# A change to a kernel

A Trainium2 kernel in raw Bass. Each change is traced through the code before it is run; then its result is given, and at the end why.

## The reference

~~~python
import numpy as np
import jax
import jax.numpy as jnp
def _softmax(x, axis=-1):
    return jax.nn.softmax(x, axis=axis)
def _gelu(x):
    return jax.nn.gelu(x, approximate=True)
def _silu(x):
    return jax.nn.silu(x)
def _sigmoid(x):
    return jax.nn.sigmoid(x)
def _layernorm(x, axis=-1, eps=1e-05):
    m = jnp.mean(x, axis=axis, keepdims=True)
    v = jnp.var(x, axis=axis, keepdims=True)
    return (x - m) / jnp.sqrt(v + eps)
def _scatter_add(tgt, idx, src, axis=0):
    return tgt.at[idx].add(src)
def _segment_sum(src, seg, n):
    return jax.ops.segment_sum(src, seg, n)
kernel_name = 'mk_seq_postln_d1_jaxref_r8_3449e5'
def setup_inputs(seed: int=0):
    np.random.seed(seed)
    _w = jnp.asarray
    def _L0_attn_setup():
        import jax, jax.numpy as jnp
        import numpy as np
        import math
        N_EMBD = 256
        N_HEAD = 16
        RATIO_KV = 4
        N_HEAD_KV = N_HEAD // RATIO_KV
        HEAD_DIM = N_EMBD // N_HEAD
        def alibi_slopes(n_heads):
            def pow2_slopes(n):
                start = 2 ** (-2 ** (-(math.log2(n) - 3)))
                return [start * start ** i for i in range(n)]
            if math.log2(n_heads).is_integer():
                return jnp.array(pow2_slopes(n_heads), dtype=jnp.float32)
            cp2 = 2 ** math.floor(math.log2(n_heads))
            base = pow2_slopes(cp2)
            if n_heads <= 2 * cp2:
                s = base + base[0::2]
            else:
                s = base + base[0::2] + base[1::2]
            return jnp.array(s[:n_heads], dtype=jnp.float32)
        key = jax.random.key(seed)
        ks = jax.random.split(key, 5)
        B, T = (4, 256)
        scale = 1.0 / math.sqrt(N_EMBD)
        x = jax.random.normal(ks[0], (B, T, N_EMBD), dtype=jnp.float32)
        Wq = jax.random.normal(ks[1], (N_EMBD, N_EMBD), dtype=jnp.float32) * scale
        Wk = jax.random.normal(ks[2], (N_EMBD, N_HEAD_KV * HEAD_DIM), dtype=jnp.float32) * scale
        Wv = jax.random.normal(ks[3], (N_EMBD, N_HEAD_KV * HEAD_DIM), dtype=jnp.float32) * scale
        Wo = jax.random.normal(ks[4], (N_EMBD, N_EMBD), dtype=jnp.float32) * scale
        return {'x': x, 'Wq': Wq, 'Wk': Wk, 'Wv': Wv, 'Wo': Wo}
    _L0_attn_in = _L0_attn_setup()
    def _L0_ffn_setup():
        import jax, jax.numpy as jnp
        import numpy as np
        E, H, I = (8, 256, 512)
        TOP_K = 1
        B, S = (1, 256)
        key = jax.random.key(seed)
        ks = jax.random.split(key, 7)
        std = 0.02
        return {'hidden_states': jax.random.normal(ks[0], (B, S, H), dtype=jnp.float32), 'router_w': jax.random.normal(ks[1], (E, H), dtype=jnp.float32) * std, 'gate_up_proj': jax.random.normal(ks[2], (E, H, 2 * I), dtype=jnp.float32) * std, 'down_proj': jax.random.normal(ks[3], (E, I, H), dtype=jnp.float32) * std, 'shared_gate_w': jax.random.normal(ks[4], (H, I), dtype=jnp.float32) * std, 'shared_up_w': jax.random.normal(ks[5], (H, I), dtype=jnp.float32) * std, 'shared_down_w': jax.random.normal(ks[6], (I, H), dtype=jnp.float32) * std}
    _L0_ffn_in = _L0_ffn_setup()
    _d = {'L0_attn_x': _L0_attn_in['x'], 'L0_attn_Wq': _L0_attn_in['Wq'], 'L0_attn_Wk': _L0_attn_in['Wk'], 'L0_attn_Wv': _L0_attn_in['Wv'], 'L0_attn_Wo': _L0_attn_in['Wo'], 'L0_ffn_router_w': _L0_ffn_in['router_w'], 'L0_ffn_gate_up_proj': _L0_ffn_in['gate_up_proj'], 'L0_ffn_down_proj': _L0_ffn_in['down_proj'], 'L0_ffn_shared_gate_w': _L0_ffn_in['shared_gate_w'], 'L0_ffn_shared_up_w': _L0_ffn_in['shared_up_w'], 'L0_ffn_shared_down_w': _L0_ffn_in['shared_down_w']}
    _x0 = _d['L0_attn_x']
    _d['L0_attn_x'] = jax.random.normal(jax.random.fold_in(jax.random.key(seed), 1), (2, 1024, 256), dtype=_x0.dtype)
    del _x0
    return _d
def reference(L0_attn_x, L0_attn_Wq, L0_attn_Wk, L0_attn_Wv, L0_attn_Wo, L0_ffn_router_w, L0_ffn_gate_up_proj, L0_ffn_down_proj, L0_ffn_shared_gate_w, L0_ffn_shared_up_w, L0_ffn_shared_down_w):
    def _L0_attn_ref(x, Wq, Wk, Wv, Wo):
        import jax, jax.numpy as jnp
        import numpy as np
        import math
        N_EMBD = 256
        N_HEAD = 16
        RATIO_KV = 4
        N_HEAD_KV = N_HEAD // RATIO_KV
        HEAD_DIM = N_EMBD // N_HEAD
        def alibi_slopes(n_heads):
            def pow2_slopes(n):
                start = 2 ** (-2 ** (-(math.log2(n) - 3)))
                return [start * start ** i for i in range(n)]
            if math.log2(n_heads).is_integer():
                return jnp.array(pow2_slopes(n_heads), dtype=jnp.float32)
            cp2 = 2 ** math.floor(math.log2(n_heads))
            base = pow2_slopes(cp2)
            if n_heads <= 2 * cp2:
                s = base + base[0::2]
            else:
                s = base + base[0::2] + base[1::2]
            return jnp.array(s[:n_heads], dtype=jnp.float32)
        B, T, C = x.shape
        rep = N_HEAD // N_HEAD_KV
        q = (x @ Wq).reshape(B, T, N_HEAD, HEAD_DIM).transpose(0, 2, 1, 3)
        k = (x @ Wk).reshape(B, T, N_HEAD_KV, HEAD_DIM).transpose(0, 2, 1, 3)
        v = (x @ Wv).reshape(B, T, N_HEAD_KV, HEAD_DIM).transpose(0, 2, 1, 3)
        k = jnp.repeat(k, rep, axis=1)
        v = jnp.repeat(v, rep, axis=1)
        scale = 1.0 / math.sqrt(HEAD_DIM)
        att = jnp.einsum('bhqd,bhkd->bhqk', q, k) * scale
        slopes = alibi_slopes(N_HEAD)
        pos = jnp.arange(T)
        rel = pos[None, :] - pos[:, None]
        alibi = slopes[:, None, None] * rel[None, :, :].astype(jnp.float32)
        alibi = jnp.repeat(alibi, rep, axis=0)[:N_HEAD]
        att = att + alibi[None]
        causal = jnp.triu(jnp.full((T, T), -jnp.inf, dtype=jnp.float32), k=1)
        att = att + causal[None, None]
        att = jax.nn.softmax(att.astype(jnp.float32), axis=-1).astype(q.dtype)
        y = jnp.einsum('bhqk,bhkd->bhqd', att, v)
        y = y.transpose(0, 2, 1, 3).reshape(B, T, C)
        return y @ Wo
    def _L0_ffn_ref(hidden_states, router_w, gate_up_proj, down_proj, shared_gate_w, shared_up_w, shared_down_w):
        import jax, jax.numpy as jnp
        import numpy as np
        E, H, I = (8, 256, 512)
        TOP_K = 1
        B, S = (1, 256)
        orig_shape = hidden_states.shape
        x = hidden_states.reshape(-1, H)
        T = x.shape[0]
        logits = x @ router_w.T
        top_vals, top_idx = jax.lax.top_k(logits, TOP_K)
        scores = jnp.full_like(logits, -jnp.inf)
        scores = scores.at[jnp.arange(T)[:, None], top_idx].set(top_vals)
        scores = jax.nn.sigmoid(scores.astype(jnp.float32)).astype(logits.dtype)
        xr = x[None, :, :] * scores.T[:, :, None]
        gate_up = jnp.einsum('eth,ehf->etf', xr, gate_up_proj)
        gate, up = jnp.split(gate_up, 2, axis=-1)
        routed = jnp.einsum('etf,efh->eth', up * jax.nn.silu(gate), down_proj)
        routed_sum = routed.sum(axis=0)
        shared = jax.nn.silu(x @ shared_gate_w) * (x @ shared_up_w) @ shared_down_w
        return (shared + routed_sum).reshape(orig_shape)
    x = L0_attn_x
    x = _layernorm(x + _L0_attn_ref(x, L0_attn_Wq, L0_attn_Wk, L0_attn_Wv, L0_attn_Wo), axis=-1)
    x = _layernorm(x + _L0_ffn_ref(x, L0_ffn_router_w, L0_ffn_gate_up_proj, L0_ffn_down_proj, L0_ffn_shared_gate_w, L0_ffn_shared_up_w, L0_ffn_shared_down_w), axis=-1)
    return x
_drawn_inputs = setup_inputs
def setup_inputs(seed=0):
    import zlib
    import numpy as np
    out = dict(_drawn_inputs(seed))
    spreads = {}
    factors = {'L0_ffn_router_w': 6.582,
     'L0_ffn_gate_up_proj': 6.186,
     'L0_ffn_down_proj': 6.175,
     'L0_ffn_shared_gate_w': 8.0,
     'L0_ffn_shared_up_w': 8.0,
     'L0_ffn_shared_down_w': 8.0}
    for name, (base, spread) in spreads.items():
        noise = np.random.default_rng([zlib.crc32(name.encode()), seed]).standard_normal(out[name].shape)
        drawn = base * np.exp(spread * noise) if base else spread * noise
        out[name] = jnp.asarray(drawn.astype(out[name].dtype))
    for name, factor in factors.items():
        out[name] = (out[name] * factor).astype(out[name].dtype)
    return out
~~~

## The kernel

This version passes the check below. Parts that the changes do not touch are left out, as marked.

~~~python
import concourse.bass as bass
from concourse import mybir
from contextlib import ExitStack
F32 = mybir.dt.float32
BF16 = mybir.dt.bfloat16
I32 = mybir.dt.int32
ALU = mybir.AluOpType
ACT = mybir.ActivationFunctionType
AX = mybir.AxisListType
P = 128
B, T, C = 2, 1024, 256
NTOK = B * T
NH, NG, D = 16, 4, 16
HG = NH // NG
NU = B * NG
E, H, I = 8, 256, 512
KC = C // P
NT = NTOK // P
CH = 512
NCH = NTOK // CH
TPC = CH // P
FC = I // P
NQ = T // P
M_ROWS, AL_ROWS = 3, 4
ROW0 = M_ROWS + AL_ROWS
Q_PART = (0, 0, 0, 1, 1, 2)
K_PART = (0, 1, 2, 0, 1, 0)
K_RUNS = ((0, 3), (3, 2), (5, 1))
KROWS = ROW0 + D * len(Q_PART)
SCALE = float(D) ** -0.5
EPS = 1e-5
MT = NTOK // P + E - 1
NZ = 4
VW = D + 1
VP = 32
STEP = 3
LOOPS = (NU - 2) // STEP
assert LOOPS * STEP == NU - 2
CF_ID, CF_SEL, CF_IOTA, CF_LE, CF_THR = 0, 128, 256, 264, 328
CF_J = CF_THR + NT
CF_TOK = CF_J + MT
CF_N = CF_TOK + NT
CB_ID, CB_MQK, CB_MKQ, CB_TRI, CB_ONE = 0, 128, 256, 768, 896
CB_N = 1024
def row_max_tiles():
    tiles = []
    for qi in range(NQ):
        w = min(qi + 1, 4) * P
        heads = [[0, 1, 2, 3]] if qi == 0 else [[0, 1], [2], [3]] if qi == 1 else [[h] for h in range(HG)]
        tiles += [(qi, hs[0], len(hs), 0, w, False) for hs in heads]
        if qi >= 4:
            w = (qi - 3) * P
            per = max(1, 4 * P // w) if w != 3 * P else 1
            tiles += [(qi, h, per, 4 * P, w, True) for h in range(0, HG, per)]
    return tiles
def prob_group(s):
    tiles = []
    for j in range(4):
        if s <= j:
            tiles.append((j, 0, j, s, s == 0, s == j))
        else:
            qi, i, at = NQ - 1 - j, s - j - 1, NQ - 2 - 2 * j
            kb = i if i < at else qi if i == at else i - 1
            tiles.append((j, 1, qi, kb, i == 0, s == GROUPS - 1))
    return tiles
def first_tiles(n):
    lots, i = len(JOBS) - FIRST_A, n - FIRST_A
    return range(i * (NA - 1) // lots, (i + 1) * (NA - 1) // lots)
JOBS = [(c, k) for c in (0, 1) for k in (0, 2)] + [(0, 1), (1, 1)] + [(c, k) for c in (2, 3) for k in (0, 2)] + [
    (2, 1), (3, 1)]
NJ = len(JOBS)
UNIT0_JOBS = 4
FIRST_A = 8
A_TILES = row_max_tiles()
NA = len(A_TILES) + 1
GROUPS = 9
SB = 3
LEAD, AHEAD = 2, 14
LONG, SHORT = "SMSMSMWMSM", "SMSMSMWMS"
ORDER = (SHORT, LONG) * 4 + (SHORT,)
assert NA % 2 == 0 and GROUPS % STEP == 0 and sum(o.count("M") for o in ORDER) == NA
def max_index(u, t, last=False):
    if t == NA - 1:
        return u * NA + NA - 1 if last else (u + 1) * NA + LEAD - 1
    if isinstance(u, int) and u == 0:
        return t
    return u * NA + (t - 1 if t < LEAD else t)
def max_stream(u):
    own = [(u, t) for t in range(NA - 1)]
    if u == 0:
        return own
    return own[:LEAD] + [(u - 1, NA - 1)] + own[LEAD:] + ([(u, NA - 1)] if u == NU - 1 else [])
def layer(nc, x_d, xT_d, wq_d, wk_d, wv_d, wo_d, rt_d, gu_d, dn_d, sg_d, su_d, sd_d, cf_d, cb_d, al_d, one_d, zero_d,
          out_d):
    with ExitStack() as ctx:
        def sb(name, shape, dt=F32):
            return ctx.enter_context(nc.sbuf_tensor(name, shape, dt))
        def sem(name):
            return ctx.enter_context(nc.semaphore(name))
        qparts_d = nc.dram_tensor("qparts", [3, NU * HG * D, T], BF16, kind="Internal").ap()
        kparts_d = nc.dram_tensor("kparts", [3, NU * D, T], BF16, kind="Internal").ap()
        yT_d = nc.dram_tensor("yT", [2, 4, VP, B * NH, P], F32, kind="Internal").ap()
        rden_d = nc.dram_tensor("rden", [B, 2, 4, NH, P], F32, kind="Internal").ap()
        xs_d = nc.dram_tensor("xs", [MT * P, C + 1], F32, kind="Internal").ap()
        acc_d = nc.dram_tensor("acc", [NTOK + NZ, C], F32, kind="Internal").ap()
        ps = ctx.enter_context(nc.psum_tensor("ps", [P, 8, 512], F32))
        wgu = sb("wgu", [P, E * KC * 2 * I])
        qk_or_dn = sb("qk_or_dn", [P, E * FC * H])
        qk16 = qk_or_dn[:, :].bitcast(BF16)
        Q6 = [qk16[:, i * HG * T:(i + 1) * HG * T].rearrange("p (h t) -> p h t", h=HG) for i in range(STEP)]
        k_at = STEP * HG * T
        K6 = [qk16[:, k_at + i * T:k_at + (i + 1) * T] for i in range(STEP)]
        wdn = qk_or_dn
        wsg = sb("wsg", [P, KC, I])
        wsu = sb("wsu", [P, KC, I])
        wsd = sb("wsd", [P, FC, H])
        x_all = sb("x_all", [P, NT, C])
        probs = sb("probs", [P, 3 * 4, 512])
        pr2 = probs[:, :, :].rearrange("p a b -> p (a b)")
        xTc = pr2[:, 0:NCH * KC * CH].rearrange("p (c k t) -> p c k t", c=NCH, k=KC)
        x1T = pr2[:, 0:KC * NTOK].rearrange("p (k t) -> p k t", k=KC)
        rows = sb("rows", [P, NT, C + 1])
        V_all = sb("V_all", [P, NU, NQ, VW])
        Vs = sb("Vs", [P, STEP, NQ, VP])
        yU = sb("yU", [P, 2, 512])
        wq = yU[:, 0, :].rearrange("p (k n) -> p k n", k=KC)
        wkv = yU[:, 1, 0:KC * P].rearrange("p (k n) -> p k n", k=KC)
        wo = sb("wo", [P, KC, C])
        rt = sb("rt", [P, KC, E])
        cf = sb("cf", [P, CF_N])
        cb = sb("cb", [P, CB_N], BF16)
        tmp = sb("tmp", [P, 4096 + 2 * (C + 1)])
        t16 = tmp[:, 0:3 * 3 * CH // 2].bitcast(BF16)
# ... lines 134 to 147 left out
        z = [rows[:, i, 0:C] for i in range(NZ)]
        mx0 = sb("mx0", [P, HG, NQ])
        mx1 = sb("mx1", [P, HG, 4])
        mrest = sb("mrest", [P, HG * NQ])
        mparts = sb("mparts", [P, 3, HG * NQ], BF16)
        mrow = sb("mrow", [3 * HG * NQ, P], BF16)
        credit = sb("credit", [1, 8])
        bst = sb("bst", [P, NT, 6])
# ... lines 156 to 173 left out
        after = sb("after", [P, MT, E])
        etf = sb("etf", [P, MT])
        et = sb("et", [P, MT], I32)
        tok = sb("tok", [P, MT], I32)
        zst = [sb(f"zst{i}", [P, 6]) for i in range(NZ)]
        zmv = [sb(f"zmv{i}", [P, 2]) for i in range(NZ)]
        zrs = [sb(f"zrs{i}", [P, 1]) for i in range(NZ)]
        idf = cf[:, CF_ID:CF_ID + P]
        sel = cf[0:NH, CF_SEL:CF_SEL + P]
        def hidden_part(c, f):
            return hT0 if f == 0 and c % 2 else hT[:, f, :]
        id16 = cb[:, CB_ID:CB_ID + P]
        mask_qk = cb[:, CB_MQK:CB_MQK + P]
        mask_kq = cb[:, CB_MKQ:CB_MKQ + HG * P]
        tri = cb[:, CB_TRI:CB_TRI + P]
        ones = cb[:, CB_ONE:CB_ONE + P]
        s_wq, s_w0, s_x, s_wo, s_wsh, s_wgu, s_wdn = (
            sem(n) for n in ("s_wq", "s_w0", "s_x", "s_wo", "s_wsh", "s_wgu", "s_wdn"))
        s_xT = [sem(f"s_xT{i}") for i in range(NCH)]
        s_prj, s_ph, s_pr, s_pm, s_pl, s_vT, s_vps, s_vev = (
            sem(n) for n in ("s_prj", "s_ph", "s_pr", "s_pm", "s_pl", "s_vT", "s_vps", "s_vev"))
        s_pw = [sem(f"s_pw{i}") for i in range(3)]
        s_one, s_seen = sem("s_one"), sem("s_seen")
        s_qk = [sem(f"s_qk{i}") for i in range(STEP)]
        s_vinit, s_vs = sem("s_vinit"), sem("s_vs")
        s_aps, s_amax, s_split, s_mparts, s_mrow = (
            sem(n) for n in ("s_aps", "s_amax", "s_split", "s_mparts", "s_mrow"))
        s_st, s_exp, s_pv, s_yev = (sem(n) for n in ("s_st", "s_exp", "s_pv", "s_yev"))
        s_yst = [sem(f"s_yst{i}") for i in range(2)]
        s_den, s_rd, s_rds = sem("s_den"), sem("s_rd"), sem("s_rds")
        s_ch = [sem(f"s_ch{i}") for i in range(NCH)]
        s_rb, s_yn, s_op, s_res, s_bn, s_rstd, s_x1, s_tp, s_x1T, s_lg = (
            sem(n) for n in ("s_rb", "s_yn", "s_op", "s_res", "s_bn", "s_rstd", "s_x1", "s_tp", "s_x1T", "s_lg"))
        s_half = sem("s_half")
        s_zero, s_zf = sem("s_zero"), sem("s_zf")
        s_rt, s_oh, s_rank, s_ez, s_score, s_slot, s_xsc = (
            sem(n) for n in ("s_rt", "s_oh", "s_rank", "s_ez", "s_score", "s_slot", "s_xsc"))
        s_sc = sem("s_sc")
        s_g, s_u, s_sg, s_h, s_dn, s_acc = (sem(n) for n in ("s_g", "s_u", "s_sg", "s_h", "s_dn", "s_acc"))
        s_xs = [sem(f"s_xs{i}") for i in range(2)]
        s_et, s_ete, s_eg, s_eu, s_es, s_eh, s_eht, s_ehe, s_ed = (
            sem(n) for n in ("s_et", "s_ete", "s_eg", "s_eu", "s_es", "s_eh", "s_eht", "s_ehe", "s_ed"))
        s_accd, s_tok = (sem(n) for n in ("s_accd", "s_tok"))
        s_zin = [sem(f"s_zin{i}") for i in range(NZ)]
        s_z, s_zst, s_zmv, s_zrs, s_fin = (sem(n) for n in ("s_z", "s_zst", "s_zmv", "s_zrs", "s_fin"))
        s_out = [sem(f"s_out{i}") for i in range(NZ)]
        S_QK = 16 * (2 + len(Q_PART) + len(K_RUNS))
        def a_bank(u, t):
            if u == 0 and t < NA - 1:
                return t % 3
            return (0, 1, 7)[max_index(u, t, u == NU - 1) % 3]
        block = ctx.enter_context(nc.Block())
        @block.sync
        def _(sp):
            def wait_for(sem, value):
                sp.wait_ge(sem, value)
                sp.sem_inc(s_seen, 1)
            def load_unit(u, i):
                load_unit_head(u, i)
                load_unit_q(u, i)
                load_unit_k(u, i)
            def load_unit_head(u, i):
                sp.dma_start(Q6[i][0:M_ROWS, :, :].rearrange("p h t -> p (h t)"), zero_d).then_inc(s_qk[i], 16)
                sp.dma_start(K6[i][M_ROWS:ROW0, :], al_d[bass.ds(u * AL_ROWS, AL_ROWS), :]).then_inc(s_qk[i], 16)
            def load_unit_q(u, i):
                for s, part in enumerate(Q_PART):
                    r = ROW0 + s * D
                    sp.dma_start(Q6[i][r:r + D, :, :], qparts_d[part, bass.ds(u * HG * D, HG * D), :]
                                 .rearrange("(h d) t -> d h t", h=HG)).then_inc(s_qk[i], 16)
            def load_unit_k(u, i):
                for s, n in K_RUNS:
                    r = ROW0 + s * D
                    sp.dma_start(K6[i][r:r + n * D, :], kparts_d[0:n, bass.ds(u * D, D), :]).then_inc(s_qk[i], 16)
            def store_y(u, bank):
                wait_for(s_yev, u * 2 + (bank + 1 + 2))
                sp.dma_start(yT_d[bank].rearrange("j d h t -> (j d) h t")[:, bass.ds(u * HG, HG), :],
                             yU[:, bank, :].rearrange("p (h t) -> p h t", h=HG)).then_inc(s_yst[bank], 16)
            def max_rows(u, i, last=False):
                sp.wait_ge(s_amax, max_index(u, NA - 1, last) + 1)
                n = HG * NQ
                for p in range(3):
                    sp.dma_start(Q6[i][p:p + 1, :, :].rearrange("o h t -> o (h t)")
                                 .rearrange("o (a b) -> o a b", a=n),
                                 mrow[p * n:(p + 1) * n, :]).then_inc(s_mrow, 16)
            def load_den(b):
                sp.dma_start(den[:, b * P:(b + 1) * P],
                             yT_d[:, :, D, b * NH:(b + 1) * NH, :].rearrange("a j h t -> (a j) h t")
                             ).then_inc(s_den, 16)
            def store_rden(b):
                sp.wait_ge(s_rd, b + 1)
                sp.dma_start(rden_d[b].rearrange("a j h t -> (a j h) t"),
                             den[:, b * P:(b + 1) * P]).then_inc(s_rds, 16)
                sp.wait_ge(s_rds, 16 * (b + 1))
            def load_yT(c):
                b, n = c // 2, D // KC
                for kc in range(KC):
                    for j in range(TPC):
                        sp.dma_start(yTc[c % 3][:, kc, j * P:(j + 1) * P],
                                     yT_d[c % 2, j, kc * n:(kc + 1) * n, b * NH:(b + 1) * NH, :]
                                     ).then_inc(s_ch[c], 16)
            def load_rden(c):
                sp.dma_start(rdc[c % 2].rearrange("h (j t) -> h j t", j=TPC),
                             rden_d[c // 2, c % 2].rearrange("j h t -> h j t")).then_inc(s_ch[c], 16)
            def step(u, k, last=False, more=True):
                if more:
                    sp.wait_ge(s_pv, u * GROUPS + 3)
                    load_unit(u + 2, (k + 2) % STEP)
                store_y(u, 0)
                if not last:
                    max_rows(u + 1, (k + 1) % STEP, isinstance(u, int) and u == NU - 2)
                store_y(u, 1)
            def load_x(c):
                sp.dma_start(xTc[:, c], xT_d[:, c * CH:(c + 1) * CH].rearrange("(k p) t -> p k t", p=P)
                             ).then_inc(s_xT[c], 16)
            load_x(0)
            sp.dma_start(wq, wq_d.rearrange("(k p) n -> p k n", p=P)).then_inc(s_wq, 16)
            sp.dma_start(wkv[:, :, 0:NG * D], wk_d.rearrange("(k p) n -> p k n", p=P)).then_inc(s_w0, 16)
            sp.dma_start(wkv[:, :, NG * D:P], wv_d.rearrange("(k p) n -> p k n", p=P)).then_inc(s_w0, 16)
            load_x(1)
            sp.dma_start(cf[:], cf_d).then_inc(s_w0, 16)
            sp.dma_start(cb[:], cb_d).then_inc(s_w0, 16)
            load_x(2)
            load_x(3)
            for i in range(STEP):
                sp.dma_start(Q6[i][M_ROWS:ROW0, :, :].rearrange("p h t -> p (h t)"), one_d).then_inc(s_one, 16)
                sp.dma_start(K6[i][0:M_ROWS, :], one_d[0:M_ROWS, 0:T]).then_inc(s_one, 16)
            for n in range(NJ):
                sp.wait_ge(s_pl, n + 1)
                c, k = JOBS[n]
                b, col = c // 2, (c % 2) * CH
                if k < 2:
                    r, m, dst = b * NH * D + k * P, P, qparts_d
                else:
                    r, m, dst = b * NG * D, NG * D, kparts_d
                sp.dma_start(dst[:, r:r + m, col:col + CH].rearrange("a r t -> r a t"),
                             parts0[n % 3][0:m, :, :]).then_inc(s_pw[n % 3], 16)
                if n == UNIT0_JOBS:
                    for i in range(3):
                        sp.wait_ge(s_pw[i], 16 * ((UNIT0_JOBS + 2 - i) // 3))
# ... lines 313 to 324 left out
            with sp.Fori(0, LOOPS, 1) as it:
                for k in range(STEP):
                    step(it * STEP + k, k)
            for u in range(LOOPS * STEP, NU):
                step(u, u % STEP, last=(u == NU - 1), more=False)
                if u == NU - 2:
                    load_den(0)
                    store_rden(0)
# ... lines 333 to 335 left out
            for i in range(2):
                sp.wait_ge(s_yst[i], 16 * (NU + 1))
            load_den(1)
            load_yT(2)
# ... lines 340 to 346 left out
            for e in range(E):
                sp.dma_start(wdn[:, e * FC * H:(e + 1) * FC * H].rearrange("p (f n) -> p f n", f=FC),
                             dn_d[e].rearrange("(f p) n -> p f n", p=P)).then_inc(s_wdn, 16)
            def load_tile(j, k):
                sp.dma_start(xs[k], xs_d[bass.ds(j * P, P), :]).then_inc(s_xs[k], 16)
# ... lines 352 to 368 left out
        def _(pe):
            pe.wait_ge(s_wq, 16)
            def job(n):
# ... lines 372 to 380 left out
                mm.then_inc(s_prj, 1)
            def values(c):
                pe.wait_ge(s_vT, c + 1)
                if c >= 1:
                    pe.wait_ge(s_vev, c)
                for t in range(TPC):
                    mm = pe.transpose(ps[:, 3, t * NG * D:(t + 1) * NG * D], vT[:, t * P:(t + 1) * P],
                                      cf[NG * D:P, CF_ID + NG * D:CF_ID + P])
                mm.then_inc(s_vps, 1)
            def max_tile(u, k, t):
                bank = a_bank(u, t)
                i = max_index(u, t, u == NU - 1)
                if i >= 3:
                    pe.wait_ge(s_amax, i - 2)
                if t == NA - 1:
                    pe.wait_ge(s_mparts, u + 1)
                    pe.transpose(ps[0:3 * HG * NQ, bank, 0:P // 2].bitcast(BF16),
                                 mparts[:, :, :].rearrange("p a b -> p (a b)"), id16).then_inc(s_aps, 1)
                    return
                qi, h0, nh, k0, w, _ = A_TILES[t]
                diag = qi * P - k0
                for i in range(nh):
                    q = Q6[k][0:KROWS, h0 + i, qi * P:(qi + 1) * P]
                    o = ps[:, bank, i * w:(i + 1) * w]
                    masked = diag < w
                    mm = pe.matmul(o, q, K6[k][0:KROWS, k0:k0 + w], start=True, stop=not masked)
                    if masked:
                        mm = pe.matmul(o[:, diag:diag + P], id16, mask_qk, start=False, stop=True)
                mm.then_inc(s_aps, 1)
            def score(u, s, p):
                k, i = u % STEP, u * (4 * GROUPS) + 4 * s + p
                _, _, qi, kb, _, _ = prob_group(s)[p]
                if s == 0 and p == 0:
                    pe.wait_ge(s_mrow, u * 48 + 48)
                    pe.wait_ge(s_vs, u + 1)
                pe.wait_ge(s_exp, i + 1)
                o = ps[:, 4 + i % SB, :]
                if kb == qi:
                    pe.matmul(o, id16, mask_kq, start=True, stop=False)
                pe.matmul(o, K6[k][0:KROWS, kb * P:(kb + 1) * P], Q6[k][0:KROWS, :, qi * P:(qi + 1) * P],
                          start=kb != qi, stop=True).then_inc(s_st, 1)
            def weigh(u, s):
                pe.wait_ge(s_exp, u * (4 * GROUPS) + 4 * s + 4 + SB)
                if s <= 1:
                    pe.wait_ge(s_yev, u * 2 + s + 1)
                for j, bank, _, kb, begins, ends in prob_group(s):
                    mm = pe.matmul(ps[32 * j:32 * j + VP, 2 + bank, :], Vs[:, u % STEP, kb, :],
                                   probs[:, 4 * (s % 3) + j, :], start=begins, stop=ends, skip_group_check=True)
                mm.then_inc(s_pv, 1)
            def some(todo, n):
                for v, t in todo[:n]:
                    if t == 0:
                        pe.wait_ge(s_qk[v % STEP], S_QK * (v // STEP + 1))
                    max_tile(v, v % STEP, t)
                del todo[:n]
            def step(u):
                todo = max_stream(u + 1)[AHEAD:] if u + 1 < NU else []
                if u + 2 < NU:
                    todo += max_stream(u + 2)[:AHEAD]
                for s in range(1, GROUPS + 1):
                    at = 0
                    for c in ORDER[s - 1]:
                        if c == "M":
                            some(todo, 1)
                        elif c == "W":
                            weigh(u, s - 1)
                        elif s < GROUPS or u + 1 < NU:
                            score(u + s // GROUPS, s % GROUPS, at)
                            at += 1
                assert not todo
            for n in range(NJ):
                if n == 1:
                    pe.wait_ge(s_w0, 16 * 4)
                job(n)
                if n and JOBS[n - 1][1] == 2:
                    values(JOBS[n - 1][0])
                if n == FIRST_A + 1:
                    pe.wait_ge(s_one, 32 * STEP)
                    pe.wait_ge(s_qk[0], S_QK)
                if n > FIRST_A:
                    for t in first_tiles(n - 1):
                        max_tile(0, 0, t)
            for t in first_tiles(NJ - 1):
                max_tile(0, 0, t)
            some(max_stream(1)[:AHEAD], AHEAD)
            for p in range(4):
                score(0, 0, p)
            for u in range(NU):
                step(u)
            def spread(c):
                pe.wait_ge(s_ch[c], 16 * (KC * TPC + 1))
                if c >= 2:
                    pe.wait_ge(s_yn, c - 1)
                pe.matmul(ps[:, c % 2, :], sel, rdc[c % 2], start=True, stop=True).then_inc(s_rb, 1)
            def project(c):
                pe.wait_ge(s_yn, c + 1)
                for t in range(TPC):
                    n = c * TPC + t
                    at = TPC - 1 - t if c % 2 else t
                    if n >= 2:
                        pe.wait_ge(s_res, n - 1)
                    for kc in range(KC):
                        mm = pe.matmul(ps[:, 2 + n % 2, 0:C], yTc[c % 3][:, kc, at * P:(at + 1) * P], wo[:, kc, :],
                                       start=kc == 0, stop=kc == KC - 1)
                    mm.then_inc(s_op, 1)
# ... lines 486 to 501 left out
            def gate_up(n):
                c, f = n // FC, n % FC
                if n >= 2:
                    pe.wait_ge(s_h, n - 1)
                for w, bank, done in ((wsg, 0, s_g), (wsu, 1, s_u)):
                    for kc in range(KC):
                        mm = pe.matmul(ps[:, bank + 2 * (n % 2), :], w[:, kc, f * P:(f + 1) * P],
                                       x1T[:, kc, c * CH:(c + 1) * CH], start=kc == 0, stop=kc == KC - 1)
                    mm.then_inc(done, 1)
            def down(c):
                pe.wait_ge(s_h, FC * (c + 1))
                for t in range(TPC):
                    n = c * TPC + t
                    if n >= 2:
                        pe.wait_ge(s_acc, n - 1)
                    for f in range(FC):
                        mm = pe.matmul(ps[:, 4 + n % 2, 0:H], hidden_part(c, f)[:, t * P:(t + 1) * P], wsd[:, f, :],
                                       start=f == 0, stop=f == FC - 1)
                    mm.then_inc(s_dn, 1)
            def rows_T(j):
                k = j % 2
                pe.wait_ge(s_xs[k], (j // 2 + 1) * 16)
                if j >= 1:
                    pe.wait_ge(s_ete, j)
                for kc in range(KC):
                    mm = pe.transpose(ps[:, 6, kc * P:(kc + 1) * P], xs[k][:, kc * P:(kc + 1) * P], idf)
                mm.then_inc(s_et, 1)
            pe.wait_ge(s_wo, 32)
            pe.wait_ge(s_yev, 2 * NU + 2)
            spread(0)
            for c in range(NCH):
# ... lines 533 to 581 left out
            def hidden_T(j):
                k = j % 2
                pe.wait_ge(s_eh, j + 1)
                if j >= 2:
                    pe.wait_ge(s_ehe, j - 1)
                for f in range(FC):
                    mm = pe.transpose(ps[:, 4 + k, f * P:(f + 1) * P], eh[k][:, f * P:(f + 1) * P], idf)
                mm.then_inc(s_eht, 1)
            def expert_down(j):
                pe.wait_ge(s_ehe, j + 1)
                if j >= 1:
                    pe.wait_ge(s_z, j)
                for f in range(FC):
                    mm = pe.matmul(ps[:, 7, 0:H], ehT[j % 2][:, f, :],
                                   wdn[:, bass.ds(experts[j] * (FC * H) + f * H, H)],
                                   start=f == 0, stop=f == FC - 1)
                mm.then_inc(s_ed, 1)
# ... lines 599 to 610 left out
        def _(act):
            def put_values(c):
                act.wait_ge(s_vps, c + 1)
                b = c // 2
                for t in range(TPC):
                    kb = (c % 2) * TPC + t
                    ins = act.activation(V_all[:, b * NG:(b + 1) * NG, kb, 0:D],
                                         ps[:, 3, t * NG * D:(t + 1) * NG * D].rearrange("p (g d) -> p g d", g=NG),
                                         ACT.Copy)
                ins.then_inc(s_vev, 1)
# ... lines 621 to 638 left out
            def weights(u, s):
                for p in range(4):
                    act.wait_ge(s_st, u * (4 * GROUPS) + 4 * s + p + 1)
                    if p == 0:
                        act.wait_ge(s_pv, u * GROUPS + s + 1)
                    act.activation(probs[:, 4 * (s % 3) + p, :], ps[:, 4 + (4 * s + p) % SB, :], ACT.Exp, scale=SCALE
                                   ).then_inc(s_exp, 1)
            def step(u, last=False):
                for s in range(1, GROUPS):
                    weights(u, s)
                    if s == 4:
                        act.wait_ge(s_pv, u * GROUPS + 4 + 3)
                        act.wait_ge(s_yst[0], u * 16 + 16)
                        act.activation(yU[:, 0, :], ps[:, 2, :], ACT.Copy).then_inc(s_yev, 1)
                if not last:
                    weights(u + 1, 0)
                act.wait_ge(s_pv, u * GROUPS + GROUPS + 3)
                act.wait_ge(s_yst[1], u * 16 + 16)
                act.activation(yU[:, 1, :], ps[:, 3, :], ACT.Copy).then_inc(s_yev, 1)
            weights(0, 0)
            with act.Fori(0, LOOPS, 1) as it:
# ... lines 660 to 674 left out
            def rows_T(j):
                k = j % 2
                act.wait_ge(s_et, j + 1)
                if j >= 2:
                    act.wait_ge(s_eu, j - 1)
                act.activation(xsT[k].rearrange("p k t -> p (k t)"), ps[:, 6, 0:C], ACT.Copy).then_inc(s_ete, 1)
                act.activation(tok[:, j:j + 1], xs[k][:, C:C + 1], ACT.Copy).then_inc(s_tok, 1)
            def silu(j):
                k = j % 2
                act.wait_ge(s_eg, j + 1)
                if j >= 2:
                    act.wait_ge(s_eh, j - 1)
                act.activation(esG[k], ps[:, 2 * k, :], ACT.Silu).then_inc(s_es, 1)
            def hidden_T(j):
                k = j % 2
                act.wait_ge(s_eht, j + 1)
                if j >= 2:
                    act.wait_ge(s_ed, j - 1)
                act.activation(ehT[k].rearrange("p f t -> p (f t)"), ps[:, 4 + k, :], ACT.Copy).then_inc(s_ehe, 1)
# ... lines 694 to 703 left out
        def _(dve):
            def reduce_tile(u, t):
                qi, h0, nh, k0, w, second = A_TILES[t]
                dve.wait_ge(s_aps, max_index(u, t) + 1)
                o = mx1[:, h0:h0 + nh, qi - 4] if second else mx0[:, h0:h0 + nh, qi]
                dve.tensor_reduce(o, ps[:, a_bank(u, t), 0:nh * w].rearrange("p (h w) -> p h w", h=nh), AX.X,
                                  ALU.max).then_inc(s_amax, 1)
# ... lines 711 to 722 left out
            dve.wait_ge(s_vev, NCH)
            dve.memset(credit[:, 0:1], 0.0).then_inc(s_exp, SB)
            dve.memset(credit[:, 1:2], 0.0).then_inc(s_pv, 3)
            dve.memset(credit[:, 2:3], 0.0).then_inc(s_yev, 2)
            dve.memset(credit[:, 3:4], 0.0).then_inc(s_yst[0], 16)
            dve.memset(credit[:, 4:5], 0.0).then_inc(s_yst[1], 16)
            def split_max(u):
                dve.wait_ge(s_amax, max_index(u, NA - 2) + 1)
                dve.tensor_tensor(mx0[:, :, 4:NQ], mx0[:, :, 4:NQ], mx1[:], ALU.max).then_inc(s_split, 1)
                dve.wait_ge(s_split, u * 4 + 1)
                m = mx0[:, :, :].rearrange("p h q -> p (h q)")
                dve.tensor_scalar(mparts[:, 0, :], m, -1.0, None, ALU.mult).then_inc(s_split, 1)
                dve.wait_ge(s_split, u * 4 + 2)
                dve.scalar_tensor_tensor(mrest[:], m, -1.0, mparts[:, 0, :], ALU.mult, ALU.subtract
# ... lines 737 to 741 left out
            def turned_max(u):
                dve.wait_ge(s_aps, max_index(u, NA - 1, u == NU - 1) + 1)
                if u > 0:
                    dve.wait_ge(s_mrow, u * 48)
                dve.tensor_copy(mrow[:], ps[0:3 * HG * NQ, a_bank(u, NA - 1), 0:P // 2].bitcast(BF16)
                                ).then_inc(s_amax, 1)
# ... lines 748 to 756 left out
            def invert(b):
                dve.wait_ge(s_den, 16 * (b + 1))
                dve.reciprocal(den[:, b * P:(b + 1) * P], den[:, b * P:(b + 1) * P]).then_inc(s_rd, 1)
            invert(0)
            def normalise(c):
                dve.wait_ge(s_rb, c + 1)
                dve.tensor_tensor(yTc[c % 3], yTc[c % 3], ps[:, c % 2:c % 2 + 1, :].broadcast_to([P, KC, CH]), ALU.mult
                                  ).then_inc(s_yn, 1)
            def residual(c):
                for n in range(c * TPC, (c + 1) * TPC):
                    dve.wait_ge(s_op, n + 1)
                    dve.tensor_tensor(x_all[:, n, :], ps[:, 2 + n % 2, 0:C], x_all[:, n, :], ALU.add).then_inc(s_res, 1)
                    dve.wait_ge(s_res, n + 1)
                    dve.bn_stats(bst[:, n, :], x_all[:, n, :]).then_inc(s_bn, 1)
                for i, n in enumerate(range(c * TPC, (c + 1) * TPC)):
                    dve.wait_ge(s_bn, 2 * TPC * c + i + 1)
                    dve.bn_aggr(mv[:, n, :], bst[:, n, :]).then_inc(s_bn, 1)
            def scale_rows(c):
                for n in range(c * TPC, (c + 1) * TPC):
                    ins = dve.tensor_scalar(x_all[:, n, :], x_all[:, n, :], mv[:, n, 0:1], rstd[:, n:n + 1],
                                            ALU.subtract, ALU.mult)
                return ins
# ... lines 779 to 791 left out
            def chain(ins):
                count[0] += 1
                ins.then_inc(s_rt, 1)
                dve.wait_ge(s_rt, count[0])
            def over_e(ap):
                return ap.rearrange("p (n o) -> p n o", o=1).broadcast_to([P, NT, E])
# ... lines 798 to 809 left out
            def hidden(n):
                c, f = n // FC, n % FC
                dve.wait_ge(s_sg, n + 1)
                dve.wait_ge(s_u, n + 1)
                if f == 0 and c >= 2:
                    dve.wait_ge(s_dn, TPC * (c - 1))
                elif f >= 1 and c >= 1:
                    dve.wait_ge(s_dn, TPC * c)
                dve.tensor_tensor(hidden_part(c, f), sG[n % 2], ps[:, 2 * (n % 2) + 1, :], ALU.mult).then_inc(s_h, 1)
# ... lines 819 to 854 left out
            def hidden_rows(j):
                k = j % 2
                dve.wait_ge(s_es, j + 1)
                dve.wait_ge(s_eu, j + 1)
                if j >= 2:
                    dve.wait_ge(s_eht, j - 1)
                dve.tensor_tensor(eh[k], esG[k], ps[:, 2 * k + 1, :], ALU.mult).then_inc(s_eh, 1)
            def add_rows(j):
                k = j % NZ
                dve.wait_ge(s_ed, j + 1)
                dve.wait_ge(s_zin[k], (j // NZ + 1) * 16)
                dve.tensor_tensor(z[k], ps[:, 7, 0:H], z[k], ALU.add).then_inc(s_z, 1)
                dve.wait_ge(s_z, j + 1)
                dve.bn_stats(zst[k][:], z[k]).then_inc(s_zst, 1)
                dve.wait_ge(s_zst, j + 1)
                dve.bn_aggr(zmv[k][:], zst[k][:]).then_inc(s_zmv, 1)
            def finish(j):
                k = j % NZ
                dve.wait_ge(s_zmv, j + 1)
                dve.wait_ge(s_zrs, 2 * j + 2)
                dve.tensor_scalar(z[k], z[k], zmv[k][:, 0:1], zrs[k][:], ALU.subtract, ALU.mult).then_inc(s_fin, 1)
# ... lines 876 to 884 left out
        def _(pool):
# ... lines 886 to 897 left out
            pool.wait_ge(s_vev, NCH)
            def values(u, k):
                pool.tensor_copy(Vs[:, k, :, 0:VW], V_all[:, bass.ds(u, 1), :, :].rearrange("p o n d -> p (o n) d")
                                 ).then_inc(s_vs, 1)
            for u in range(2):
                values(u, u)
            def load_gate_up(e):
                pool.dma_start(wgu[:, e * KC * 2 * I:(e + 1) * KC * 2 * I].rearrange("p (k n) -> p k n", k=KC),
                               gu_d[e].rearrange("(k p) n -> p k n", p=P)).then_inc(s_wgu, 16)
            def zero_slots():
                pool.wait_ge(s_zero, 1 + NZ)
                xs_t = xs_d.rearrange("(n p) c -> p n c", p=P)
                pool.dma_start(xs_t[:, 0:NT, :], rows[:]).then_inc(s_zf, 16)
                pool.dma_start(xs_t[:, NT:MT, :], rows[:, 0:MT - NT, :]).then_inc(s_zf, 16)
                pool.dma_start(acc_d[NTOK:NTOK + NZ, :], rows[0:NZ, 0, 0:C]).then_inc(s_zf, 16)
            for u in range(NU - 2):
                pool.wait_ge(s_pv, u * GROUPS + 3)
                values(u + 2, (u + 2) % STEP)
                if u == 1:
                    zero_slots()
                if u >= 2:
                    for e in range(2 * u - 4, 2 * u - 2):
                        load_gate_up(e)
            def inverse_root(c, done, value, out_sem, n_out):
                v = slice(c * TPC, (c + 1) * TPC)
                pool.wait_ge(done, value)
                pool.tensor_scalar(rstd[:, v], mv[:, v, 1], EPS, None, ALU.add).then_inc(s_half, 1)
                pool.wait_ge(s_half, n_out)
                pool.tensor_tensor(rstd[:, v], rstd[:, v], half[:, v], ALU.pow).then_inc(out_sem, 1)
            for c in range(NCH):
                inverse_root(c, s_bn, 2 * TPC * (c + 1), s_rstd, c + 2)
            pool.wait_ge(s_slot, 1)
            pool.wait_ge(s_score, 1)
            pool.wait_ge(s_zf, 48)
            pool.tensor_copy(rows[:, :, C], cf[:, CF_TOK:CF_TOK + NT]).then_inc(s_xsc, 1)
            for n in range(NT):
                pool.tensor_scalar(rows[:, n, 0:C], x_all[:, n, :], score[:, n:n + 1], None, ALU.mult
                                   ).then_inc(s_xsc, 1)
            for n in range(NT):
                pool.wait_ge(s_xsc, n + 2)
                pool.indirect_dma_start(xs_d, bass.IndirectOffsetOnAxis(ap=slot[:, n:n + 1], axis=0), rows[:, n, :],
                                        None).then_inc(s_sc, 16)
            pool.wait_ge(s_sc, 16 * NT)
            pool.wait_ge(s_accd, 16 * NCH)
            def fetch(j):
                pool.wait_ge(s_tok, j + 1)
                if j >= NZ:
                    pool.wait_ge(s_out[j % NZ], (j // NZ) * 16)
                pool.indirect_dma_start(z[j % NZ], None, acc_d, bass.IndirectOffsetOnAxis(ap=tok[:, j:j + 1], axis=0)
                                        ).then_inc(s_zin[j % NZ], 16)
            def spread_of(j):
                k = j % NZ
                pool.wait_ge(s_zmv, j + 1)
                pool.tensor_scalar(zrs[k][:], zmv[k][:, 1:2], EPS, None, ALU.add).then_inc(s_zrs, 1)
                pool.wait_ge(s_zrs, 2 * j + 1)
                pool.tensor_tensor(zrs[k][:], zrs[k][:], half[:, 0:1], ALU.pow).then_inc(s_zrs, 1)
            def store(j):
                pool.wait_ge(s_fin, j + 1)
                pool.indirect_dma_start(out_d, bass.IndirectOffsetOnAxis(ap=tok[:, j:j + 1], axis=0), z[j % NZ], None
                                        ).then_inc(s_out[j % NZ], 16)
            for j in range(2):
# ... lines 959 to 966 left out
def constants():
    bf16 = mybir.dt.np(BF16)
    import numpy as np
    cf = np.zeros((P, CF_N), np.float32)
    cf[:, CF_ID:CF_ID + P] = np.eye(P)
    cf[0:NH, CF_SEL:CF_SEL + P] = np.arange(P)[None, :] % NH == np.arange(NH)[:, None]
    cf[:, CF_IOTA:CF_IOTA + E] = np.arange(E) - E
    cf[:, CF_THR:CF_THR + NT] = np.arange(NT) * P
    cf[:, CF_LE:CF_LE + E * E] = (np.arange(E)[None, :] <= np.arange(E)[:, None]).ravel()
    cf[:, CF_J:CF_J + MT] = np.arange(MT)
    cf[:, CF_TOK:CF_TOK + NT] = np.arange(NT)[None, :] * P + np.arange(P)[:, None]
    big = -3e38
    a = np.arange(P)
    cb = np.zeros((P, CB_N), np.float32)
    cb[:, CB_ID:CB_ID + P] = np.eye(P)
    cb[:, CB_MQK:CB_MQK + P] = np.where(a[None, :] > a[:, None], big, 0)
    cb[:, CB_MKQ:CB_MKQ + HG * P] = np.tile(np.where(a[:, None] > a[None, :], big, 0), (1, HG))
    cb[:, CB_TRI:CB_TRI + P] = a[:, None] < a[None, :]
    cb[:, CB_ONE:CB_ONE + P] = 1
    cb = cb.astype(bf16)
    base = 2.0 ** (-2.0 ** -1)
    slopes = np.array([base * base ** i for i in range(NG)], np.float32).astype(np.float64)
    rest = np.arange(T)[None, :] * slopes[:, None] / SCALE
    al = np.zeros((NG, AL_ROWS, T), bf16)
    for p in range(AL_ROWS):
        al[:, p] = rest.astype(bf16)
        rest = rest - al[:, p].astype(np.float64)
    al = np.concatenate([al.reshape(NG * AL_ROWS, T)] * B)
    one = np.ones((AL_ROWS, HG * T), bf16)
    zero = np.zeros((M_ROWS, HG * T), bf16)
    return {"cf": cf, "cb": cb, "al": al, "one": one, "zero": zero}
def kernel(L0_attn_x, L0_attn_Wq, L0_attn_Wk, L0_attn_Wv, L0_attn_Wo, L0_ffn_router_w, L0_ffn_gate_up_proj,
           L0_ffn_down_proj, L0_ffn_shared_gate_w, L0_ffn_shared_up_w, L0_ffn_shared_down_w):
    import numpy as np
    import concourse.bacc as bacc
    from concourse.bass_utils import run_bass_kernel_spmd
    x = np.ascontiguousarray(L0_attn_x).reshape(NTOK, C)
    arrays = {
        "x": x, "xT": np.ascontiguousarray(x.T), "wq": L0_attn_Wq, "wk": L0_attn_Wk, "wv": L0_attn_Wv,
        "wo": np.asarray(L0_attn_Wo).reshape(NH, D, C).transpose(1, 0, 2).reshape(NH * D, C),
        "rt": np.ascontiguousarray(np.asarray(L0_ffn_router_w).T),
        "gu": L0_ffn_gate_up_proj,
        "dn": L0_ffn_down_proj, "sg": L0_ffn_shared_gate_w, "su": L0_ffn_shared_up_w, "sd": L0_ffn_shared_down_w,
    }
    arrays = {n: np.ascontiguousarray(a) for n, a in arrays.items()} | constants()
    nc = bacc.Bacc("TRN2", target_bir_lowering=False, num_devices=1)
    aps = [nc.dram_tensor(f"in_{n}", a.shape, mybir.dt.from_np(a.dtype), kind="ExternalInput").ap()
           for n, a in arrays.items()]
    out = nc.dram_tensor("out", (NTOK + NZ, C), F32, kind="ExternalOutput").ap()
    layer(nc, *aps, out)
    r = run_bass_kernel_spmd(nc, [{f"in_{n}": a for n, a in arrays.items()}], core_ids=[0])
    return r.results[0]["out"][:NTOK].reshape(B, T, C)
~~~

## The check

Each version is built for the chip and then run in the instruction-level simulator with its race detector on. The run must end, and the outputs must be finite and agree with the reference within bounds. A version can fail by a data race, a semaphore race, a deadlock, NaN or inf, wrong values, a read of memory that it has not written, or a refusal by the build. The simulator fills memory that was never written with NaN and refuses most reads of bytes that still belong to an earlier tile.

## Change 1, to the kernel above

~~~diff
--- before.py
+++ after.py
@@ -26,7 +26,11 @@
 Q_PART = (0, 0, 0, 1, 1, 2)
 K_PART = (0, 1, 2, 0, 1, 0)
 K_RUNS = ((0, 3), (3, 2), (5, 1))
-KROWS = ROW0 + D * len(Q_PART)
+TH0 = ROW0 + D * len(Q_PART)
+SUBS = 32
+TH = NQ * (P // SUBS - 1)
+KROWS = TH0 + TH
+assert KROWS <= P
 SCALE = float(D) ** -0.5
 EPS = 1e-5
 MT = NTOK // P + E - 1
@@ -40,8 +44,8 @@
 CF_J = CF_THR + NT
 CF_TOK = CF_J + MT
 CF_N = CF_TOK + NT
-CB_ID, CB_MQK, CB_MKQ, CB_TRI, CB_ONE = 0, 128, 256, 768, 896
-CB_N = 1024
+CB_ID, CB_MQK, CB_TRI, CB_ONE = 0, 128, 256, 384
+CB_N = 512
 def row_max_tiles():
     tiles = []
     for qi in range(NQ):
@@ -62,7 +66,7 @@
             qi, i, at = NQ - 1 - j, s - j - 1, NQ - 2 - 2 * j
             kb = i if i < at else qi if i == at else i - 1
             tiles.append((j, 1, qi, kb, i == 0, s == GROUPS - 1))
-    return tiles
+    return sorted(tiles, key=lambda tile: tile[2] != tile[3])
 def first_tiles(n):
     lots, i = len(JOBS) - FIRST_A, n - FIRST_A
     return range(i * (NA - 1) // lots, (i + 1) * (NA - 1) // lots)
@@ -90,7 +94,7 @@
     if u == 0:
         return own
     return own[:LEAD] + [(u - 1, NA - 1)] + own[LEAD:] + ([(u, NA - 1)] if u == NU - 1 else [])
-def layer(nc, x_d, xT_d, wq_d, wk_d, wv_d, wo_d, rt_d, gu_d, dn_d, sg_d, su_d, sd_d, cf_d, cb_d, al_d, one_d, zero_d,
+def layer(nc, x_d, xT_d, wq_d, wk_d, wv_d, wo_d, rt_d, gu_d, dn_d, sg_d, su_d, sd_d, cf_d, cb_d, al_d, one_d, zero_d, thq_d, thk_d,
           out_d):
     with ExitStack() as ctx:
         def sb(name, shape, dt=F32):
@@ -184,7 +188,6 @@
             return hT0 if f == 0 and c % 2 else hT[:, f, :]
         id16 = cb[:, CB_ID:CB_ID + P]
         mask_qk = cb[:, CB_MQK:CB_MQK + P]
-        mask_kq = cb[:, CB_MKQ:CB_MKQ + HG * P]
         tri = cb[:, CB_TRI:CB_TRI + P]
         ones = cb[:, CB_ONE:CB_ONE + P]
         s_wq, s_w0, s_x, s_wo, s_wsh, s_wgu, s_wdn = (
@@ -198,7 +201,7 @@
         s_vinit, s_vs = sem("s_vinit"), sem("s_vs")
         s_aps, s_amax, s_split, s_mparts, s_mrow = (
             sem(n) for n in ("s_aps", "s_amax", "s_split", "s_mparts", "s_mrow"))
-        s_st, s_exp, s_pv, s_yev = (sem(n) for n in ("s_st", "s_exp", "s_pv", "s_yev"))
+        s_st, s_exp, s_mask, s_pv, s_yev = (sem(n) for n in ("s_st", "s_exp", "s_mask", "s_pv", "s_yev"))
         s_yst = [sem(f"s_yst{i}") for i in range(2)]
         s_den, s_rd, s_rds = sem("s_den"), sem("s_rd"), sem("s_rds")
         s_ch = [sem(f"s_ch{i}") for i in range(NCH)]
@@ -297,6 +300,8 @@
             for i in range(STEP):
                 sp.dma_start(Q6[i][M_ROWS:ROW0, :, :].rearrange("p h t -> p (h t)"), one_d).then_inc(s_one, 16)
                 sp.dma_start(K6[i][0:M_ROWS, :], one_d[0:M_ROWS, 0:T]).then_inc(s_one, 16)
+                sp.dma_start(Q6[i][TH0:KROWS, :, :].rearrange("p h t -> p (h t)"), thq_d).then_inc(s_one, 16)
+                sp.dma_start(K6[i][TH0:KROWS, :], thk_d).then_inc(s_one, 16)
             for n in range(NJ):
                 sp.wait_ge(s_pl, n + 1)
                 c, k = JOBS[n]
@@ -415,17 +420,17 @@
                     pe.wait_ge(s_vs, u + 1)
                 pe.wait_ge(s_exp, i + 1)
                 o = ps[:, 4 + i % SB, :]
-                if kb == qi:
-                    pe.matmul(o, id16, mask_kq, start=True, stop=False)
                 pe.matmul(o, K6[k][0:KROWS, kb * P:(kb + 1) * P], Q6[k][0:KROWS, :, qi * P:(qi + 1) * P],
-                          start=kb != qi, stop=True).then_inc(s_st, 1)
+                          start=True, stop=True).then_inc(s_st, 1)
             def weigh(u, s):
                 pe.wait_ge(s_exp, u * (4 * GROUPS) + 4 * s + 4 + SB)
                 if s <= 1:
                     pe.wait_ge(s_yev, u * 2 + s + 1)
-                for j, bank, _, kb, begins, ends in prob_group(s):
+                if s < GROUPS - 1:
+                    pe.wait_ge(s_mask, u * (GROUPS - 1) + s + 1)
+                for p, (j, bank, _, kb, begins, ends) in enumerate(prob_group(s)):
                     mm = pe.matmul(ps[32 * j:32 * j + VP, 2 + bank, :], Vs[:, u % STEP, kb, :],
-                                   probs[:, 4 * (s % 3) + j, :], start=begins, stop=ends, skip_group_check=True)
+                                   probs[:, 4 * (s % 3) + p, :], start=begins, stop=ends, skip_group_check=True)
                 mm.then_inc(s_pv, 1)
             def some(todo, n):
                 for v, t in todo[:n]:
@@ -455,7 +460,7 @@
                 if n and JOBS[n - 1][1] == 2:
                     values(JOBS[n - 1][0])
                 if n == FIRST_A + 1:
-                    pe.wait_ge(s_one, 32 * STEP)
+                    pe.wait_ge(s_one, 64 * STEP)
                     pe.wait_ge(s_qk[0], S_QK)
                 if n > FIRST_A:
                     for t in first_tiles(n - 1):
@@ -910,14 +915,22 @@
                 pool.dma_start(xs_t[:, 0:NT, :], rows[:]).then_inc(s_zf, 16)
                 pool.dma_start(xs_t[:, NT:MT, :], rows[:, 0:MT - NT, :]).then_inc(s_zf, 16)
                 pool.dma_start(acc_d[NTOK:NTOK + NZ, :], rows[0:NZ, 0, 0:C]).then_inc(s_zf, 16)
-            for u in range(NU - 2):
-                pool.wait_ge(s_pv, u * GROUPS + 3)
-                values(u + 2, (u + 2) % STEP)
-                if u == 1:
-                    zero_slots()
-                if u >= 2:
-                    for e in range(2 * u - 4, 2 * u - 2):
-                        load_gate_up(e)
+            zero = pool.to_reg(0.0)
+            def mask_probs(u, s):
+                pool.wait_ge(s_exp, u * (4 * GROUPS) + 4 * s + 1 + SB)
+                tile = probs[:, 4 * (s % 3), :].rearrange("p (h t) -> p h t", h=HG)
+                pool.affine_select(tile, tile, [[0, HG], [1, P]], ALU.is_ge, zero, base=0, channel_multiplier=-1
+                                   ).then_inc(s_mask, 1)
+            for u in range(NU):
+                for s in range(GROUPS - 1):
+                    mask_probs(u, s)
+                    if s == 1 and u + 2 < NU:
+                        pool.wait_ge(s_pv, u * GROUPS + 3)
+                        values(u + 2, (u + 2) % STEP)
+                    if s == 3 and u == 1:
+                        zero_slots()
+                    if s in (3, 5) and 2 <= u < NU - 2:
+                        load_gate_up(2 * u - 4 + s // 5)
             def inverse_root(c, done, value, out_sem, n_out):
                 v = slice(c * TPC, (c + 1) * TPC)
                 pool.wait_ge(done, value)
@@ -980,7 +993,6 @@
     cb = np.zeros((P, CB_N), np.float32)
     cb[:, CB_ID:CB_ID + P] = np.eye(P)
     cb[:, CB_MQK:CB_MQK + P] = np.where(a[None, :] > a[:, None], big, 0)
-    cb[:, CB_MKQ:CB_MKQ + HG * P] = np.tile(np.where(a[:, None] > a[None, :], big, 0), (1, HG))
     cb[:, CB_TRI:CB_TRI + P] = a[:, None] < a[None, :]
     cb[:, CB_ONE:CB_ONE + P] = 1
     cb = cb.astype(bf16)
@@ -994,7 +1006,10 @@
     al = np.concatenate([al.reshape(NG * AL_ROWS, T)] * B)
     one = np.ones((AL_ROWS, HG * T), bf16)
     zero = np.zeros((M_ROWS, HG * T), bf16)
-    return {"cf": cf, "cb": cb, "al": al, "one": one, "zero": zero}
+    at = np.array([t for t in range(T) if t % P and t % SUBS == 0])
+    thk = (np.arange(T)[None, :] >= at[:, None]).astype(bf16)
+    thq = np.tile(np.where(np.arange(T)[None, :] < at[:, None], -1e37, 0), (1, HG)).astype(bf16)
+    return {"cf": cf, "cb": cb, "al": al, "one": one, "zero": zero, "thq": thq, "thk": thk}
 def kernel(L0_attn_x, L0_attn_Wq, L0_attn_Wk, L0_attn_Wv, L0_attn_Wo, L0_ffn_router_w, L0_ffn_gate_up_proj,
            L0_ffn_down_proj, L0_ffn_shared_gate_w, L0_ffn_shared_up_w, L0_ffn_shared_down_w):
     import numpy as np
~~~

### Trace

1. The diff, in order.
- Constants: `TH0`=7+96=103, `TH`=8·3=24, `KROWS`=127.
- `cb` drops `mask_kq`: `CB_TRI`=256, `CB_ONE`=384, `CB_N`=512.
- `prob_group` is sorted, tiles with `qi == kb` first.
- `layer` gains `thq_d, thk_d`; semaphore `s_mask` is new.
- SP: two more DMAs per slot into `Q6[i]` and `K6[i]` rows 103..126 on `s_one`.
- `score`: mask matmul removed, `start=True`; `weigh`: waits on `s_mask`, reads `probs` by `p`.
- PE wait on `s_one` becomes 64·STEP.
- Pool: `mask_probs` per group 0..7; `values`, `zero_slots`, `load_gate_up` re-placed in that loop.
- `constants` builds `thq`, `thk`.

2. Does every group 0..7 have exactly one diagonal tile, now at p=0? For `s <= j` the diagonal is s==j, so s=0..3 give j=s. For s>j, i=s-j-1 equals at=6-2j when s=7-j, so s=4..7 give j=3..0. Group 8 would need j=-1: none. Pool masks 0..7 only, and `weigh` skips the wait at s=8. The counts agree.

3. Do score, exp and weigh name the same tile? `score` takes `prob_group(s)[p]`, `weights` writes `probs[:, 4 * (s % 3) + p, :]`, and `weigh` enumerates the same sorted list and reads slot p. Its output still goes by j to partitions 32j in bank 2+`bank`. Each j occurs once per group, in its own quadrant, and the Trainium skill's PSUM page makes a start clear bits by bank and quadrant, so changing the order of j's does not disturb another group's sum. This closes.

4. Threshold rows: who writes 103..126 before the first read? The two new DMAs do, with shapes [24,4096] and [24,1024]; `at` has 32-8=24 entries. `load_unit_q` and `load_unit_k` end at row 7+96=103, `load_unit_head` writes rows 0..6 and `max_rows` rows 0..2, so none of these overwrites them. Per slot there are now four DMAs of 16 on `s_one`: 3·64=192, the full total, and PE waits for 192 before unit 0's first `max_tile`. Every later use is behind that on PE. The dict order cf, cb, al, one, zero, thq, thk matches the new signature, with `out` last.

5. What do they add? The product is -1e37 for each `at` with q<at<=k, so nothing when k<=q, and other products are zero. In a diagonal block at most three thresholds are active. In `max_tile` these meet `mask_qk`: 3·1e37 plus 3e38, with bf16 rounding at most about 3.31e38, against fp32's 3.40e38. Could this become -inf? Not at these figures. Each row max includes k=q, so the maximum stays right. In non-diagonal tiles k<q, so no threshold is active.

6. Scores without `mask_kq`: entries above the diagonal across a 32-step fall by at least 1e37 and exp gives 0. Entries with k>q in the same 32-block stay unmasked and may be positive relative to the row max. Could exp overflow? The steepest slope is 2^-0.5, times 31 is about 22; the content part, scaled q·k/4 with q and k of unit spread, adds perhaps 10 to 15. exp(37) is about 1e16, finite in fp32 `probs`. A real overflow needs about 88. These values must be removed before `weigh`, though.

7. The removal: `affine_select` with pattern `[[0, HG], [1, P]]`, multiplier -1, `is_ge`. The value is t-p. Score's stationary operand is K6, so partitions are k and free is (h, q); keep q>=k, fill 0. That is the causal rule, diagonal kept. The operand is SBUF, fp32, legal for this `affine_select` on GpSimd, which lacks PSUM. In-place input and output share partitions, so each Q7 core reads its own sixteen. The fill comes as `pool.to_reg(0.0)`; the Trainium skill does not say how that register is encoded, and nothing printed contradicts it.

8. Ordering exp → mask → weigh. Pool waits `s_exp` >= 36u+4s+1+SB. With the credit of 3, exp (u,s,0) brings the count to 36u+4s+4: equal. First trip: 4. Middle, u=3, s=4: 108+16+4=128. Last, u=7, s=7: 252+28+4=284. `weigh` waits `s_mask` >= 8u+s+1: 1, 29, 64; Pool issues exactly 64. Can the count of 4 be met without the credit? PE's `score` waits `s_exp` >= 1 before any score exists, so the credit comes first.

9. Slot reuse: ACT writes slot s%3 after `s_pv` >= 9u+s+1, which with the credit of 3 means group s-3 is weighed. That weigh waited for its mask, so ACT's overwrite follows Pool's write transitively. Group 8 tiles are unmasked and covered as before. Tiles p=1..3 written by ACT during the select are other bytes. `pr2`'s later use as `x1T` follows the final `weigh`, hence every mask.

10. Can Pool, now in the critical path, form a cycle? At unit u it masks groups 0 and 1, then waits `s_pv` >= 9u+3, meaning all of unit u-1 weighed. `weigh(u-1,8)` has no mask wait and PE issues it in `step(u-1)` before `score(u,1)`. Mask (u,1) needs exp (u,1,0), which needs `s_pv` >= 9u+2, met by `weigh(u-1,7)`, whose mask is earlier in Pool's order. At u=0 the wait is 3, the credit. `score(u+2,0,0)` needs `s_vs` >= u+3, given in unit u after s=1, long before. No cycle.

11. Moved Pool work: `values(u+2)` keeps its wait, so slot (u-1)%3 is free. `load_gate_up(2 * u - 4 + s // 5)` gives e=0,1 at u=2 and 6,7 at u=5: all eight once. `zero_slots` at u=1, s=3 waits `s_zero` >= 5; who increments `s_zero` is left out. If that depended on later attention work, Pool would now block the masks; no printed line shows this.

12. PE neighbours: with the mask matmul gone, each score is one matmul with start and stop, waiting `s_exp` >= i+1 for its bank 4+i%3. ACT's bank index (4s+p)%3 agrees, 36 being a multiple of 3. `tri` and `ones` stay inside 512 columns, and `cb` shrinks.

13. Weighing: the riskiest new access is Pool's in-place select on `probs` between ACT's write and PE's read. It is closed by `pool.wait_ge(s_exp, ...+1+SB)` and `pe.wait_ge(s_mask, ...)`, with ACT's reuse behind `s_pv`. Residual doubt lies with `to_reg(0.0)` and the unseen source of `s_zero`. The forecast is a pass.

Verdict before the run: it passes the check (chance of passing: 87 in 100).

### Result

The version passed the check. It also gave the right result on a Trainium2 chip.

## Why change 1 passed

A near version produced NaN or inf:

~~~text
NonfiniteError: ps has 24576 nonfinite elements, 37.5%
~~~

From that version to this one:

~~~diff
--- before.py
+++ after.py
@@ -1009,5 +1009,5 @@
     at = np.array([t for t in range(T) if t % P and t % SUBS == 0])
     thk = (np.arange(T)[None, :] >= at[:, None]).astype(bf16)
-    thq = np.tile(np.where(np.arange(T)[None, :] < at[:, None], -1e38, 0), (1, HG)).astype(bf16)
+    thq = np.tile(np.where(np.arange(T)[None, :] < at[:, None], -1e37, 0), (1, HG)).astype(bf16)
     return {"cf": cf, "cb": cb, "al": al, "one": one, "zero": zero, "thq": thq, "thk": thk}
 def kernel(L0_attn_x, L0_attn_Wq, L0_attn_Wk, L0_attn_Wv, L0_attn_Wo, L0_ffn_router_w, L0_ffn_gate_up_proj,
~~~

The easiest place to break is the sum in `max_tile`'s diagonal blocks. Each block now gets the threshold rows from `thq` and `thk` and, on top, `mask_qk`, whose masked entries are -3e38. An entry whose key lies in a later 32-key sub-block than its query has one to three active thresholds. With -1e37 the worst sum is about -3.3e38, inside fp32's limit of about 3.40e38 even after bf16 rounding, so the row maximum reads finite numbers. The line is `np.where(np.arange(T)[None, :] < at[:, None], -1e37, 0)`.

With -1e38 a single threshold already gives about -4e38, past the limit. The message fits to the element: 6 of the 16 sub-blocks of a 128 by 128 block lie wholly above the diagonal, which is 37.5%. The first tile of `row_max_tiles` holds four heads of width 128, so 4·6144 = 24576 nonfinite values in 128·512. That this tile is the one named is likely; the message names only `ps`. The rule is fp32 range, from the code's constants; the finiteness check comes from the message. What the near version does on a chip is not run.

After the scores, `affine_select` clears what the thresholds leave within a 32-block, before `weigh` passes its `s_mask` wait.

The trace in hindsight. The forecast was right. Step 5 decided the risk that the near version shows: its "3·1e37 plus 3e38" is the sum that stays finite, and the near message confirms its margin. Steps 8 and 9 closed the new Pool access to `probs`; 4, 128, 284 and 1, 29, 64 recount correctly.



Step 6 leaned on a guess, "perhaps 10 to 15", for the content part; the run met no overflow there. Step 7 left `to_reg(0.0)` open and step 11 the unseen source of `s_zero`. The pass in simulator and on chip settles that both work in this version.

To carry over. When a mask is added as extra matmul rows, add its largest accumulated value to every other mask that lands on the same PSUM entry, and compare the sum with fp32's limit, not each constant alone.
